# A change to a kernel

A Trainium2 kernel in Tile. Each change is traced through the code before it is run; then its result is given, and at the end why.

## The inputs

From the reference program:

~~~python
kernel_name = 'mk_adj_preln_d4_adj_64_060e91'
~~~

The reference program's inputs, by name, type and shape:

~~~text
x: float32 [4096, 64]
adj: float32 [4096, 4096]
L0_gnn_W: float32 [64, 64]
L0_gnn_b: float32 [64]
L0_gnn_scale: float32 []
L0_gnn_Wq: float32 [64, 64]
L0_gnn_bq: float32 [64]
L0_gnn_scale_q: float32 []
L0_gnn_Wk: float32 [64, 64]
L0_gnn_bk: float32 [64]
L0_gnn_scale_k: float32 []
L0_gnn_att_bias: float32 []
L0_gnn_att_scale: float32 []
L1_gnn_weight: float32 [64, 64]
L1_gnn_bias: float32 [64]
L2_gnn_t: float32 [1]
L3_gnn_W: float32 [64, 128]
~~~

## The kernel

This version passes the check below. Parts that the changes do not touch are left out, as marked.

~~~python
import random
from collections import deque
from contextlib import ExitStack
from types import SimpleNamespace
import concourse.bass as bass
import concourse.tile as tile
from concourse import mybir
from concourse.masks import make_identity
from concourse._compat import with_exitstack
F32 = mybir.dt.float32
BF16 = mybir.dt.bfloat16
FP8 = mybir.dt.float8e4
FP16 = mybir.dt.float16
I16 = mybir.dt.int16
AF = mybir.ActivationFunctionType
GUESS, SHARE = 515594453.0, 0.0624625
ALU = mybir.AluOpType
AX = mybir.AxisListType
I32 = mybir.dt.int32
PSUM = bass.MemoryType.PSUM
N = 4096
D = 64
P = 128
NT = N // P
IB = 512
NIB = N // IB
CI = IB // P
CG = 2
NG = NT // CG
QUAD = P // NT
EPS = 1e-5
MAX_NEIGH = 100
LANES = 2
KEPT = P - LANES
UP, STEP = 2.0**23, 2.0**11
V_B, V_BQK, V_BIAS, V_SC = 0, D, 3 * D, 4 * D
NV = 4 * D + 5
W_L, W_QK, W_1, W_X = 0, D, 3 * D, 4 * D
NW = 5 * D
# ... lines 40 to 49 left out
):
    nc = tc.nc
    cpool = ctx.enter_context(tc.tile_pool(name="const", bufs=1))
    vec = cpool.tile([P, NV], F32, name="vec")
# ... lines 54 to 56 left out
    w_sb = cpool.tile([P, NW], F32, name="w_sb")
    wxn_sb = cpool.tile([P, 2, D], F32, name="wxn_sb")
    def weights_in():
        for s in range(2):
            nc.sync.dma_start(out=w_sb[s * D : (s + 1) * D, :], in_=wts)
    def more_in():
        for s in range(2):
            half = slice(s * D, (s + 1) * D)
            nc.sync.dma_start(out=wxn_sb[half, 0, :], in_=wts[:, W_X : W_X + D])
            nc.sync.dma_start(out=wxn_sb[half, 1, :], in_=wnb[0:D, 0:D])
    one = cpool.tile([P, 1], F32, name="one")
    nc.vector.memset(one, 1.0)
    eps = cpool.tile([P, 1], F32, name="eps")
    nc.vector.memset(eps, EPS)
    eps_up = cpool.tile([P, 1], F32, name="eps_up")
    nc.vector.memset(eps_up, EPS / UP / UP)
    ident = cpool.tile([P, P], F32, name="ident")
    make_identity(nc, ident)
    fold = cpool.tile([P, D], F32, name="fold")
    nc.vector.tensor_tensor(fold, ident[:, 0:D], ident[:, D:P], ALU.add)
    after = cpool.tile([P, P], BF16, name="after")
    beyond = cpool.tile([P, P], BF16, name="beyond")
    pair = cpool.tile([P, NT], BF16, name="pair")
    apart = cpool.tile([P, P], BF16, name="apart")
    later = cpool.tile([P, P], BF16, name="later")
    lane = cpool.tile([P, 2 * NT - 1], BF16, name="lane")
    part = cpool.tile([P, QUAD], BF16, name="part")
    exp_s = cpool.tile([P, 3], F32, name="exp_s")
    nc.scalar.activation(exp_s, scal[:, 0:3], AF.Exp)
    tried = cpool.tile([P, 1], F32, name="tried")
    nc.scalar.activation(tried, exp_s[:, 0:1], AF.Sqrt)
    att_a = cpool.tile([P, 1], F32, name="att_a")
    att_c = cpool.tile([P, 1], F32, name="att_c")
# ... lines 90 to 92 left out
    UNIT = 2.0 ** (127 - MAX_NEIGH)
    level = cpool.tile([P, 2], F32, name="level")
# ... lines 95 to 97 left out
    turn_v = cpool.tile([P, 1], F32, name="turn_v")
    odd = cpool.tile([P, NIB * NT], F32, name="odd")
    nc.gpsimd.memset(odd, 0.0)
    def bc(col, r):
        return col.unsqueeze(2).to_broadcast([P, r, D])
    def over_rows(v, r):
        return v.unsqueeze(1).to_broadcast([P, r, v.shape[-1]])
    def model(general):
        sfx = "_g" if general else ""
        stack = ExitStack()
        def pool(name, bufs, on=stack, **kw):
            return on.enter_context(tc.tile_pool(name=name + sfx, bufs=bufs, **kw))
        HR = 8
        ROWS = ((16, 16), (0, 16))
        main = pool("main", 1)
        x_sb = main.tile([P, NT, D], F32, name="x_sb" + sfx)
        rdegs = main.tile([P, NT], F32, name="rdegs" + sfx)
        def rows_in(gr):
            r0, n = ROWS[gr]
            for r in range(r0, r0 + n, HR):
                rows = slice(r, r + HR)
                nc.sync.dma_start(out=x_sb[:, rows, :], in_=x[:, rows, :])
# ... lines 120 to 126 left out
        def get_mask(mp, ib):
            masks[ib] = mp.tile([P, NT, IB], FP8, name=f"mask{ib}{sfx}")
        loaded = [0]
        def load_masks(n):
            while n and not general and loaded[0] < len(todo) and todo[loaded[0]][0] in masks:
                ib, g = todo[loaded[0]]
                nc.gpsimd.dma_start(out=masks[ib][:, g * CG : (g + 1) * CG, :], in_=adjt[ib, g])
                loaded[0] += 1
                n -= 1
        EARLY = 4
        CHECKED = 3
        ATTS = 2 if general else 6
        parts = pool("parts", 1)
        s2a = parts.tile([P, NT, 2, D], FP16, name="s2a" + sfx)
        apart_m = {0: parts.tile([P, QUAD, IB], FP8, name="apart_m0" + sfx)}
# ... lines 142 to 146 left out
        epi = pool("epi", 1)
# ... lines 148 to 152 left out
        ck = None if general else pool("ck", 1, l0)
        kpool = pool("kpool", 1, l0)
        fb = kpool.tile([P, NT, D], F32, name="fb" + sfx)
        kt = kpool.tile([P, NT // 2, P], F32, name="kt" + sfx)
        def rows_tile(name, tag, on=epi, bufs=1, dtype=F32):
            return on.tile([P, CI, D], dtype, tag=name, name=f"{name}{tag}{sfx}", bufs=bufs)
        def small(name, tag, on=epi, n=CI):
            return on.tile([P, n], F32, tag=name, name=f"{name}{tag}{sfx}")
        def evacuated(ib, acc, layer, scale=None, vector=False, third=False):
            on, bufs = (epi, 1) if third or layer == 0 else (evac, 2)
            asb = on.tile([P, IB], F32, tag="asb", name=f"asb{layer}_{ib}{sfx}", bufs=bufs)
            if scale is None:
                nc.scalar.copy(asb, acc)
            elif vector:
                nc.vector.tensor_scalar(asb, acc, scale, None, ALU.mult)
            elif isinstance(scale, float):
                nc.scalar.activation(asb, acc, AF.Copy, scale=scale)
            else:
                nc.scalar.activation(asb, acc, AF.Identity, scale=scale)
            return asb
        def turned(asb, b, tag, adding=False):
            shape = (P, CI, D if adding else P)
            if b is None:
                pt = pm.tile(list(shape), F32, tag="pr", name=f"pt{tag}{sfx}")
# ... lines 177 to 184 left out
            return pt
        def halves_added(to, asb, pt, scale=None):
            v = asb.rearrange("p (c i) -> p c i", c=CI)
            if scale is None:
                nc.scalar.copy(v, pt)
            else:
                for c in range(CI):
                    nc.scalar.activation(
                        v[:, c, :], pt[:, c, :], AF.Copy, scale=scale[:, c : c + 1]
                    )
            yield
            nc.gpsimd.tensor_tensor(to, v[:, :, 0:D], v[:, :, D:P], ALU.add)
            yield
        def split(h, s2, rows, steps=2):
            nc.gpsimd.tensor_scalar(s2[:, rows, 0, :], h, 1.0 / STEP, None, ALU.mult)
            for _ in range(steps):
                yield
            nc.vector.scalar_tensor_tensor(
                s2[:, rows, 1, :], s2[:, rows, 0, :], -STEP, h, ALU.mult, ALU.add
            )
        def rsqrt(v, tag, on=epi, n=CI, key=""):
            y, a = (small(f"rs_{a}{key}", tag, on, n) for a in "ya")
            nc.vector.tensor_scalar(
                y.bitcast(I32), v.bitcast(I32), -0.5, 1597463007.0, ALU.mult, ALU.add
            )
            for _ in range(3):
                nc.gpsimd.tensor_tensor(a, y, y, ALU.mult)
                nc.gpsimd.tensor_tensor(a, a, v, ALU.mult)
                nc.gpsimd.tensor_scalar(a, a, -0.5, 1.5, ALU.mult, ALU.add)
                nc.gpsimd.tensor_tensor(y, y, a, ALU.mult)
            return y
        def norm(rows, h, tag, table, up=UP, by_act=False):
            xr = x_sb[:, rows, :]
            st, va = small("st", tag), small("va", tag)
            sq = rows_tile("sq", tag)
            if by_act:
                for c in range(CI):
                    nc.scalar.activation(
                        sq[:, c, :], xr[:, c, :], AF.Copy, scale=-1.0 / D,
                        accum_out=st[:, c : c + 1],
                    )
# ... lines 226 to 228 left out
            yield
            xc = rows_tile("xc", tag)
            nc.gpsimd.tensor_tensor(xc, xr, bc(st, CI), ALU.add)
            yield
            if by_act:
                for c in range(CI):
                    nc.scalar.activation(
                        sq[:, c, :], xc[:, c, :], AF.Square, accum_out=va[:, c : c + 1]
                    )
            else:
                nc.scalar.activation(sq, xc, AF.Square)
                yield
                nc.vector.tensor_reduce(va, sq, AX.X, ALU.add)
            if table:
                yield
                rs = small("rs", tag)
                nc.scalar.activation(
                    rs, va, AF.Sqrt, bias=eps if up == 1.0 else eps_up, scale=1.0 / D / up / up
                )
                yield
                nc.vector.reciprocal(rs, rs)
            else:
                nc.vector.tensor_scalar(va, va, 1.0 / D / up / up, EPS / up / up, ALU.mult, ALU.add)
                rs = rsqrt(va, tag)
                yield
                yield
                yield
            h = xc if h is None else h
            if by_act:
                for c in range(CI):
                    nc.scalar.activation(
                        h[:, c, :], xc[:, c, :], AF.Relu, scale=rs[:, c : c + 1]
                    )
            else:
                nc.vector.scalar_tensor_tensor(h, xc, 0.0, bc(rs, CI), ALU.max, ALU.mult)
            yield
            return h
        jobs = deque()
        def push(job, lag):
            jobs.append([job, lag])
        def step():
            for job in list(jobs):
                if job[0] is not None and next(job[0], jobs) is jobs:
                    job[0] = None
                job[1] -= 1
                if job[1] > 0:
                    break
            while jobs and jobs[0][0] is None and jobs[0][1] <= 0:
                jobs.popleft()
        ready = {}
        def need(layer, t):
            while t // CI not in ready.setdefault(layer, set()):
                assert jobs
                step()
        def drain():
            while jobs:
                step()
        def block(ib):
            return slice(ib * CI, (ib + 1) * CI)
        def load(stream, ib, g, name):
            at = stream.tile([P, CG, IB], F32, tag="at", name=f"{name}_{ib}_{g}{sfx}")
            nc.sync.dma_start(out=at, in_=adjt[ib, g])
            return at
        checks = deque(() if general else range(NIB * NT))
        more = []
        def lane_of(ib, n):
            return masks[ib][KEPT + n : KEPT + n + 1, :, :]
        def apart_rows(ib, n):
            return apart_m[ib // QUAD][n * NT : (n + 1) * NT, ib % QUAD, :]
        def taken(ib):
            for n in range(LANES):
                nc.sync.dma_start(out=apart_rows(ib, n), in_=lane_of(ib, n))
        fetched = deque()
        def fetch(tiles):
            if not checks:
                return
            k = checks.popleft()
            ib, t = divmod(k, NT)
            if tiles == 2 and k % 2 == 0:
                checks.popleft()
                at = more[0].tile([P, CG, IB], F32, tag="ckw", name=f"ckw_{k}", bufs=more[1])
                nc.sync.dma_start(out=at, in_=adjt[ib, t // CG])
            else:
                at = ck.tile([P, IB], F32, tag="ck", name=f"ck_{k}", bufs=CHECKED)
                nc.sync.dma_start(out=at, in_=adjt[ib, t // CG][:, t % CG, :])
            fetched.append((k, at))
        AHEAD = 3
        def check(tiles=1):
            for _ in range(1 if tiles == 1 else AHEAD - len(fetched)):
                fetch(tiles)
            if fetched:
                k, at = fetched.popleft()
                nc.vector.scalar_tensor_tensor(
                    at, at, 0.0, at, ALU.not_equal, ALU.not_equal, accum_out=odd[:, k : k + 1]
                )
# ... lines 324 to 327 left out
        pp = pool("pp0", 2, l0, space=PSUM)
# ... lines 329 to 335 left out
        brow = pro.tile([P, 3 * D], BF16, name="brow" + sfx)
        ones = pro.tile([P, P], BF16, name="ones" + sfx)
        nc.vector.memset(ones, 1.0)
        def bias_rows():
            v = vec[:, V_B : V_B + 3 * D]
            sel = pro.tile([P, 3], F32, name="sel" + sfx)
            high = pro.tile([P, 3 * D], BF16, name="high" + sfx)
            left, part = (
                pro.tile([P, 3 * D], F32, name=f"brow_{a}{sfx}") for a in ("left", "part")
            )
            total = pro.tile([P, 3 * D], F32, name="brow_sum" + sfx)
# ... lines 347 to 356 left out
        class Listing:
            HOP, TURN, TRIALS = 0.15, 0.12, 2500
            def __init__(self):
                self.parts = []
            def add(self, engine, us, emit, *after, takes=(), frees=None, at=0.0, form=None):
                part = SimpleNamespace(
                    engine=engine, us=us, emit=emit, after=after, takes=takes, frees=frees, at=at,
                    form=form, n=len(self.parts), then=[], place=None,
                )
                for q in after:
                    q.then.append(part)
                self.parts.append(part)
                return part
# ... lines 370 to 425 left out
        def root(y, a, tag):
            z, q = (small(f"n{b}{tag}", "", pro, a.shape[1]) for b in "zq")
            nc.vector.tensor_scalar(
                z.bitcast(I32), a.bitcast(I32), 0.5, GUESS, ALU.mult, ALU.add
            )
            for share, to in ((SHARE, z), (0.25, y)):
                nc.vector.reciprocal(q, z)
                nc.vector.scalar_tensor_tensor(q, q, share, a, ALU.mult, ALU.mult)
                nc.vector.tensor_tensor(to, q, z, ALU.add)
        tables, flats = [], []
        TURN = ("pm", "pa")
        def turn_tile(part, name, shape=(P, CI, P)):
            on, tag = (pm, "pr") if part.place == "pm" else (pa0, "pa")
            return on.tile(list(shape), F32, tag=tag, name=name + sfx)
        def before0(todo, gr, bias):
            v = SimpleNamespace()
            r0, R = ROWS[gr]
            HALF = range(R // HR)
            K, HK = R // 2, HR // 2
            lead = gr == 0
            def add(engine, us, emit, *after, **kw):
                return todo.add(engine, us, emit, *after, **kw)
            def rows(u):
                return slice(r0 + u * HR, r0 + (u + 1) * HR)
            def of(u, n=1):
                return slice(u * HR * n, (u + 1) * HR * n)
            def buffer(tag, name, shape):
                return pro.tile(shape, F32, tag=f"{tag}{gr}", name=f"{name}{gr}{sfx}")
            def numbers(name, n=1):
                return small(f"{name}{gr}", "", pro, R * n)
            def begin(_):
                v.st, v.va = numbers("st"), numbers("va")
                v.xc, v.sq = buffer("A", "xc", [P, R, D]), buffer("B", "sq", [P, R, D])
            def mean(u):
                def emit(_):
                    if u == 0:
                        begin(_)
                    nc.vector.tensor_reduce(v.st[:, of(u)], x_sb[:, rows(u), :], AX.X, ALU.add)
                return emit
            def scaled(_):
                nc.vector.tensor_scalar(v.st, v.st, -1.0 / D, None, ALU.mult)
            def centred(u):
                return lambda _: nc.vector.tensor_tensor(
                    v.xc[:, of(u), :], x_sb[:, rows(u), :], bc(v.st[:, of(u)], HR), ALU.add
                )
            def squared(to, frm, part):
                return lambda _: nc.scalar.activation(
                    getattr(v, to)[:, part, :], getattr(v, frm)[:, part, :], AF.Square
                )
            def variance(u):
                return lambda _: nc.vector.tensor_reduce(
                    v.va[:, of(u)], v.sq[:, of(u), :], AX.X, ALU.add
                )
            def rooted(_):
                v.rs = numbers("rs")
                nc.scalar.activation(v.rs, v.va, AF.Sqrt, bias=eps, scale=1.0 / D)
            def inverted(_):
                nc.vector.reciprocal(v.rs, v.rs)
            def normed(u):
                return lambda _: nc.vector.scalar_tensor_tensor(
                    v.xc[:, of(u), :], v.xc[:, of(u), :], 0.0, bc(v.rs[:, of(u)], HR),
                    ALU.max, ALU.mult,
                )
# ... lines 489 to 500 left out
            def turned_half(frm, u, name):
                def emit(part):
                    frm_rows = frm(u)
                    pt = turn_tile(part, f"pt_{name}{gr}_{u}", (P, HR // 2, P))
                    for k in range(HR // 2):
                        nc.tensor.transpose(
                            pt[:, k, :],
                            frm_rows[:, 2 * k : 2 * k + 2, :].rearrange("p c d -> p (c d)"), ident,
                        )
                    setattr(v, f"pt{name}{u}", pt)
                return emit
            def laid(to, u, name):
                def emit(_):
                    if to is None:
                        into = kt[:, r0 // 2 : (r0 + R) // 2, :]
                    else:
                        if not hasattr(v, to):
                            setattr(v, to, buffer("B", to, [P, K, P]))
                        into = getattr(v, to)
                    nc.scalar.copy(into[:, u * HK : (u + 1) * HK, :], getattr(v, f"pt{name}{u}"))
                return emit
            def across(frm, name, needs, to, waits=()):
                done = []
                for u in HALF:
                    t = add("PE", 0.7, turned_half(frm, u, name), *needs[u], takes=TURN)
                    done.append(add("ACT", 0.6, laid(to, u, name), t, *waits, frees=t))
                return done
            ht = across(lambda u: v.xc[:, of(u), :], "h", [[x] for x in xn], "ht")
            def product(frm, pairs, n, first, start, name):
                w = n * D
                sets = K if n == 1 else HK
                def emit(_):
                    if start:
                        v.ps = ppro.tile([P, CG, IB], F32, tag="ps", name=f"ps_{name}{gr}{sfx}")
# ... lines 535 to 559 left out
            def h_out(u):
                def emit(_):
                    if not hasattr(v, "t"):
                        v.t = buffer("A", "t", [P, 2, K, D])
                    k = slice(u * HK, (u + 1) * HK)
                    nc.scalar.copy(
                        v.t[:, :, k, :], v.ps.rearrange("p s (k d) -> p s k d", d=D)[:, :, k, :]
                    )
                return emit
# ... lines 569 to 572 left out
            def times(name, frm, n):
                def emit(_):
                    sg = numbers(f"sg{name}", n)
                    nc.scalar.activation(sg, getattr(v, frm)[:, :, :, 0], AF.Sigmoid)
                    setattr(v, f"sg{name}", sg)
                return emit
            def squares(name, frm, buf, n, j):
                def emit(_):
                    if j == 0:
                        setattr(v, f"sq{name}", buffer(buf, f"sq{name}", [P, R * n, D]))
                    part = slice(j * HR, (j + 1) * HR)
                    nc.scalar.activation(
                        getattr(v, f"sq{name}")[:, part, :], getattr(v, frm + "f")[:, part, :],
                        AF.Square,
                    )
                return emit
            def time_sums(name, n, scales):
                def emit(_):
                    tm, t2 = numbers(f"tm{name}", n), numbers(f"t2{name}", n)
                    sg = getattr(v, f"sg{name}")
                    for j in range(n):
                        nc.vector.tensor_scalar(
                            tm[:, j::n], sg[:, j::n], exp_s[:, scales + j : scales + j + 1], 1.1,
                            ALU.mult, ALU.add,
                        )
                    nc.vector.tensor_tensor(t2, tm, tm, ALU.mult)
                    setattr(v, f"tm{name}", tm)
                    setattr(v, f"t2{name}", t2)
                return emit
            def norms(name, n, j):
                def emit(_):
                    if j == 0:
                        setattr(v, f"rr{name}", numbers(f"rr{name}", n))
                    part = slice(j * HR, (j + 1) * HR)
                    nc.vector.tensor_reduce(
                        getattr(v, f"rr{name}")[:, part], getattr(v, f"sq{name}")[:, part, 1:D],
                        AX.X, ALU.add,
                    )
                return emit
            def ratio(name, n):
                def emit(_):
                    rr, t2 = getattr(v, f"rr{name}"), getattr(v, f"t2{name}")
                    nc.vector.tensor_scalar(rr, rr, 1e-8, None, ALU.max)
                    nc.vector.reciprocal(rr, rr)
                    nc.vector.scalar_tensor_tensor(t2, t2, -1.0, rr, ALU.add, ALU.mult)
                    root(rr, t2, f"{name}{gr}")
                return emit
            def factors(name, frm, buf, n, scales, frm_parts, waits):
                def flat(_):
                    setattr(v, frm + "f", flatten(getattr(v, frm)))
                    times(name, frm + "t", n)(_)
                def flatten(t):
                    if n == 1:
                        setattr(v, frm + "t", t)
                        return t.rearrange("p s k d -> p (s k) d")
                    setattr(v, frm + "t", t.rearrange("p u s k d -> p (u s) k d"))
                    return t.rearrange("p u s k d -> p (u s k) d")
# ... lines 630 to 641 left out
            def by_half(a):
                return a.rearrange("p (k s) d -> p s k d", s=2)
            def h_rows(u):
                def emit(_):
                    k = slice(u * HK, (u + 1) * HK)
                    rr = v.rrh.rearrange("p (s k) -> p s k", s=2)[:, :, k]
                    nc.vector.tensor_tensor(
                        by_half(fb[:, rows(u), :]), v.t[:, :, k, :],
                        rr.unsqueeze(3).to_broadcast([P, 2, HK, D]), ALU.mult,
                    )
                return emit
            def h_times(u):
                def emit(_):
                    k = slice(u * HK, (u + 1) * HK)
                    nc.scalar.copy(
                        fb[:, rows(u), 0].rearrange("p (k s) -> p s k", s=2),
                        v.tmh.rearrange("p (s k) -> p s k", s=2)[:, :, k],
                    )
                return emit
# ... lines 661 to 664 left out
            def q_out(u):
                def emit(_):
                    if u == 0:
                        v.tq = buffer("C", "tq", [P, len(HALF), 2, 2 * HK, D])
                    nc.scalar.copy(v.tq[:, u].rearrange("p s k d -> p s (k d)"), v.ps)
                return emit
            for u in HALF:
                pairs = [(k, u * HK + k) for k in range(HK)]
                qs.append(
                    add(
                        "PE", 1.3, product("hq", pairs, 2, W_QK, True, f"q{u}"), hq[u], *tq,
                        takes=("ps",),
                    )
# ... lines 678 to 680 left out
            def qk_rows(u, j, engine):
                def emit(_):
                    if j == 1 and u == 0:
                        v.kr = buffer("A", "kr", [P, R, D])
                    part = slice(u * 2 * HR, (u + 1) * 2 * HR)
                    r3 = v.rrq[:, part].rearrange("p (s k j) -> p s k j", s=2, j=2)[:, :, :, j]
                    to = v.kr[:, of(u), :] if j else q_sb[:, rows(u), :]
                    engine.tensor_tensor(
                        by_half(to),
                        v.tq[:, u].rearrange("p s (k j) d -> p s k j d", j=2)[:, :, :, j, :],
                        r3.unsqueeze(3).to_broadcast([P, 2, HK, D]), ALU.mult,
                    )
                return emit
            def qk_times(u, j):
                def emit(_):
                    part = slice(u * 2 * HR, (u + 1) * 2 * HR)
                    to = v.kr[:, of(u), :] if j else q_sb[:, rows(u), :]
                    nc.scalar.mul(
                        to[:, :, 0].rearrange("p (k s) -> p s k", s=2),
                        v.tmq[:, part].rearrange("p (s k j) -> p s k j", s=2, j=2)[:, :, :, j],
                        (-1.0, 1.0)[j],
                    )
                return emit
# ... lines 704 to 707 left out
            for u in reversed(HALF):
# ... lines 709 to 712 left out
                fq[u] = add("ACT", 0.23, qk_times(u, 0), q)
            ktd = across(lambda u: v.kr[:, of(u), :], "k", [[x] for x in krw], None)
            return hw, fq, ktd
        def count_constants():
            tmp = epi.tile([P, 2, P], F32, tag="sup", name="tri")
            tri, diag = tmp[:, 0, :], tmp[:, 1, :]
            nc.gpsimd.memset(tri, 1.0)
            nc.gpsimd.affine_select(
                out=tri,
                in_=tri,
                compare_op=ALU.is_gt,
                fill=0.0,
                base=0,
                pattern=[[-1, P]],
                channel_multiplier=1,
            )
            nc.gpsimd.memset(part, 0.0)
            nc.gpsimd.memset(beyond, 0.0)
            nc.gpsimd.memset(pair, 0.0)
            nc.gpsimd.memset(apart, 0.0)
            nc.gpsimd.memset(later, 0.0)
            own = float(MAX_NEIGH * 128)
            for n in range(LANES):
                at = slice(n * NT, (n + 1) * NT)
                eye = ident[at, at]
                nc.gpsimd.tensor_scalar(pair[at, :], eye, 1.0, None, ALU.mult)
                nc.gpsimd.tensor_scalar(apart[at, at], eye, own, None, ALU.mult)
                if n > 0:
                    nc.gpsimd.tensor_scalar(apart[at, 0:NT], eye, -128.0, None, ALU.mult)
                yield
            yield
            yield
            nc.vector.tensor_scalar(diag, ident, float(MAX_NEIGH * 128), None, ALU.mult)
            nc.vector.scalar_tensor_tensor(after, tri, -128.0, diag, ALU.mult, ALU.add)
            nc.vector.memset(after[:, KEPT:P], 0.0)
            for q in range(QUAD):
                lanes = slice(q * NT, (q + 1) * NT)
                nc.gpsimd.tensor_scalar(beyond[lanes, lanes], tri[lanes, lanes], 1.0, None, ALU.mult)
                for n in range(LANES):
                    nc.gpsimd.tensor_scalar(
                        later[lanes, n * NT : (n + 1) * NT], tri[lanes, lanes], -128.0, None, ALU.mult
                    )
                nc.vector.memset(part[lanes, q : q + 1], 1.0)
            nc.vector.memset(lane, 0.0)
            nc.vector.memset(lane[:, NT - 1 : NT], 1.0)
        stream0 = pool("stream0", 1, l0) if general else None
        spare, turn = [], [0]
        edge = [False]
        qts = {}
        def queries_turned(ib, pt):
            for k in range(CI // 2):
                c = ib * CI + 2 * k
                nc.tensor.transpose(
                    pt[:, k, :], q_sb[:, c : c + 2, :].rearrange("p c d -> p (c d)"), ident
                )
        def queries_laid(ib, pt):
            qt = work.tile([P, IB], F32, tag="qt", name=f"qt_{ib}{sfx}", bufs=2)
            to = qt.rearrange("p (k c i) -> p k c i", k=CI // 2, c=2)
            for c in range(2):
                for s in range(2):
                    nc.scalar.copy(
                        to[s * D : (s + 1) * D, :, c, :], pt[c * D : (c + 1) * D, 0 : CI // 2, :]
                    )
            qts[ib] = qt
        def queries(ib):
            for _ in range(3):
                yield
            while not edge[0]:
                yield
            pt = pm.tile([P, CI, P], F32, tag="pr", name=f"pq_{ib}{sfx}")
            queries_turned(ib, pt)
            yield
            queries_laid(ib, pt)
        def rows0(ib, asb):
# ... lines 787 to 793 left out
            sup = rows_tile("sup", tag)
# ... lines 795 to 800 left out
            nc.vector.scalar_tensor_tensor(inn, sq[:, :, 0], -2.0, inn, ALU.mult, ALU.add)
            nc.vector.scalar_tensor_tensor(inn, inn, -1.0, inn, ALU.mult, ALU.max)
            nc.vector.tensor_scalar(inn, inn, 1e-8, None, ALU.max)
            rs = rsqrt(inn, tag)
            nc.gpsimd.tensor_tensor(sup, sup, bc(rs, CI), ALU.mult)
            nc.gpsimd.tensor_tensor(x_sb[:, rows, :], x_sb[:, rows, :], sup, ALU.add)
            yield
            yield
            yield
            yield
            h = yield from norm(rows, None, tag, False)
            yield from split(h, s2a, rows, 4 if ib < 2 else 2)
            ready.setdefault(1, set()).add(ib)
# ... lines 814 to 816 left out
        def scores(ib, g):
            turn[0] = (turn[0] + 1) % 3
            on = spare[0] if spare and turn[0] == 0 else pp
            ps = on.tile([P, CG, IB], F32, tag="pp", name=f"ps_{ib}_{g}{sfx}")
            for c in range(CG):
                half = slice(c * D, (c + 1) * D)
                nc.tensor.matmul(
                    ps[:, c, :], kt[half, g, :], qts[ib][half, :], start=True, stop=True
                )
            return ps
        def att_tile(ib, g):
            return work.tile(
                [P, CG, IB], F32, tag="att", name=f"att_{ib}_{g}{sfx}", bufs=ATTS
            )
        def sigmoids(ps, to=None):
            to = ps if to is None else to
            nc.scalar.activation(to, ps, AF.Sigmoid, bias=att_c, scale=att_a)
            return to
        def masked(ib, g, frm, att):
            mask = masks[ib][:, g * CG : (g + 1) * CG, :]
            if general:
                at = load(stream0, ib, g, "at0")
                nc.vector.tensor_tensor(att, frm, at, ALU.mult)
                nc.vector.tensor_scalar(mask, at, 0.0, None, ALU.not_equal, saturate=False)
            else:
                nc.vector.tensor_tensor(att, frm, mask, ALU.mult)
        def gather(acc, lhs, g, rhs, at):
            for c in range(CG):
                t = g * CG + c
                nc.tensor.matmul(
                    acc[c * D : (c + 1) * D, :], lhs[:, t, :], rhs[:, c, :],
                    start=(at == 0), stop=(at == NG - 1), skip_group_check=True,
                )
        def first_rows_and_block():
# ... lines 851 to 863 left out
            def turn_q(ib):
                def emit(part):
                    v.pt[ib] = turn_tile(part, f"pq_{ib}")
                    queries_turned(ib, v.pt[ib])
                return emit
# ... lines 869 to 876 left out
            def make_room(_):
                v.acc = pa0.tile([P, IB], F32, tag="pa", name=f"acc0_{last}{sfx}")
# ... lines 879 to 887 left out
                def emit_scores(_, tile=tile):
                    tile.ps = scores(tile.ib, tile.g)
                def emit_sigmoids(_, tile=tile):
                    tile.att = sigmoids(tile.ps, att_tile(tile.ib, tile.g))
                def emit_masked(_, tile=tile):
                    masked(tile.ib, tile.g, tile.att, tile.att)
                    if tile.ib != last:
                        v.att.append((tile.ib, tile.g, tile.att))
                def emit_gather(_, tile=tile):
                    gather(v.acc, fb, tile.g, tile.att, v.at)
                    v.at += 1
# ... lines 899 to 912 left out
            v.idle = pp.tile([P, CG, IB], F32, tag="pp", name="idle" + sfx)
# ... lines 914 to 930 left out
        with tc.manual_schedule():
# ... lines 932 to 941 left out
            def on():
                step()
                next(asking, None)
# ... lines 945 to 948 left out
            LEAVING = {100: 3, 104: 2, 108: 1, 112: 0}
            for size in sizes:
# ... lines 951 to 967 left out
                for ib, g, att in late:
                    at = done % NG
                    if at == 0:
                        acc = pa0.tile([P, IB], F32, tag="pa", name=f"acc0_{ib}{sfx}")
# ... lines 972 to 986 left out
        fa = parts_b.tile([P, NT, D], F32, name="fa" + sfx)
        if not general:
            s2b = parts_b.tile([P, NT, 2, D], FP16, name="s2b")
            more[:] = pool("ck2", 1), 4
        evac = pool("evac", 1)
        apart_m[1] = parts_b.tile([P, QUAD, IB], FP8, name="apart_m1" + sfx)
        apart_s = parts_b.tile([P, 2 * D], FP16, name="apart_s" + sfx)
# ... lines 994 to 996 left out
        def bank(b, name, shape=(P, IB)):
            return banks.tile(list(shape), F32, tag=f"bank{b}", name=name + sfx)
        COUNTS = (0, 1, 2, 5, 6)
        SUMS = (2, 5, 6, 0, 1)
        sums_begun = [0]
        def next_sum(layer, ib):
            sums_begun[0] += 1
            return bank(SUMS[(sums_begun[0] - 1) % len(SUMS)], f"acc{layer}_{ib}")
        def flagged(flag):
# ... lines 1006 to 1014 left out
            pf = pm.tile([P, CI], F32, tag="pr", name="pf")
# ... lines 1016 to 1018 left out
        def rows1(ib, asb):
# ... lines 1020 to 1023 left out
            pt = pm.tile([P, CI, D], F32, tag="pr", name=f"pr{tag}{sfx}")
# ... lines 1025 to 1038 left out
        def chunks_counted(quad, meanwhile):
            pc = bank(3 + quad, f"many{quad}")
            for t in range(NT):
                for q in range(QUAD):
                    nc.tensor.matmul(
                        pc[q * NT : (q + 1) * NT, :], lane[:, NT - 1 - t : 2 * NT - 1 - t],
                        masks[quad * QUAD + q][:, t, :],
                        start=(t == 0), stop=(t == NT - 1), skip_group_check=True,
                    )
                if t in meanwhile:
                    meanwhile[t]()
                if t % 8 == 0:
                    step()
            many[quad] = work1.tile([P, IB], BF16, name=f"many{quad}{sfx}")
            nc.scalar.copy(many[quad], pc)
        def weights_scaled():
            wn = wxn_sb[:, 1, :]
            size = work1.tile([P, D], F32, name="wn_size")
# ... lines 1057 to 1066 left out
            EXP = 2.0**23
# ... lines 1068 to 1077 left out
        def degrees_of(quad):
            pd = pm.tile([P, CI, QUAD], F32, tag="pr", name=f"pd_{quad}")
# ... lines 1080 to 1086 left out
            to = rdegs[:, rows].rearrange("p (s c) -> p s c", s=QUAD)
            nc.vector.tensor_scalar(to, pd.rearrange("p c s -> p s c"), 1.0, None, ALU.max)
            nc.vector.reciprocal(rdegs[:, rows], rdegs[:, rows])
            nc.vector.tensor_scalar(rdegs[:, rows], rdegs[:, rows], turn_v, None, ALU.mult)
        def both(s2, t):
            return s2[:, t, :, :].rearrange("p k d -> p (k d)")
        GROUPS = ((0, 1), (2, 3), (4, 5), (6, 7))
        MOST = 120.0
        many, turns = {}, [0]
        def given_back(ib):
            for n in range(LANES):
                nc.sync.dma_start(out=lane_of(ib, n), in_=apart_rows(ib, n))
        def numbered(quad):
            pn = bank(COUNTS[turns[0] % len(COUNTS)], f"pn_{quad}")
            turns[0] += 1
            nc.tensor.matmul(
                pn, beyond, many[quad], start=True, stop=False, skip_group_check=True
            )
            for q in range(QUAD):
                nc.tensor.matmul(
                    pn[q * NT : (q + 1) * NT, :], pair, apart_m[quad][:, q, :],
                    start=False, stop=q == QUAD - 1, skip_group_check=True,
                )
            two = work1.tile([P, LANES, IB], FP8, tag="two", name=f"two_{quad}{sfx}")
            nc.vector.tensor_scalar(two[:, 0, :], pn, MOST, None, ALU.min, saturate=False)
            nc.vector.scalar_tensor_tensor(
                two[:, 1, :], pn, MOST, two[:, 0, :], ALU.min, ALU.subtract,
                saturate=False,
            )
            for q in range(QUAD):
                rows = slice(q * NT, (q + 1) * NT)
                for n in range(LANES):
                    queue = nc.scalar if n and quad == 0 and q < 2 else nc.sync
                    queue.dma_start(
                        out=lane_of(quad * QUAD + q, n).bitcast(F32),
                        in_=two[rows, n, :].bitcast(F32),
                    )
        def features_apart():
            for n in range(LANES):
                nc.sync.dma_start(
                    out=apart_s[n * NT : (n + 1) * NT, :],
                    in_=s2a[KEPT + n : KEPT + n + 1, :, :, :].rearrange("p t k d -> p t (k d)"),
                )
        def counted(units):
            cnts = []
            for ib, t in units:
                cnt = bank(COUNTS[turns[0] % len(COUNTS)], f"cnt_{ib}_{t}")
                turns[0] += 1
                by, what = after, masks[ib][:, max(t, 0), :]
                if t < 0:
                    by, what = apart, apart_m[ib // QUAD][:, ib % QUAD, :]
                nc.tensor.matmul(cnt, by, what, start=True, stop=True, skip_group_check=True)
                cnts.append(cnt)
            for cnt, (ib, t) in zip(cnts, units):
                if t < 0:
                    lanes = slice(ib % QUAD * NT, (ib % QUAD + 1) * NT)
                    nc.tensor.matmul(
                        cnt, later[lanes, :], many[ib // QUAD][lanes, :],
                        start=False, stop=True, skip_group_check=True,
                    )
            return cnts
        def weights(units, cnts, k):
            ws = []
            for s, (cnt, (ib, t)) in enumerate(zip(cnts, units)):
                w = work1.tile([P, IB], I16, tag=f"w{s}", name=f"w_{ib}_{t}{sfx}", bufs=2)
                if s == 1 or (s == 3 and k % 8 == 1):
                    nc.vector.tensor_scalar(w, cnt, 0.0, None, ALU.max)
                else:
                    nc.scalar.activation(w, cnt, AF.Relu)
                ws.append(w.bitcast(BF16))
            return ws
        with tc.manual_schedule():
            accs = {}
            def products(units, ws):
                for (ib, t), w in zip(units, ws):
                    if t == NT - 1:
                        accs[ib] = bank(3 + ib % 2, f"acc1_{ib}")
                    need(1, max(t, 0))
                    nc.tensor.matmul(
                        accs[ib], apart_s if t < 0 else both(s2a, t), w,
                        start=(t == NT - 1), stop=False, skip_group_check=True,
                    )
                    if t < 0:
                        push(rows1(ib, evacuated(ib, accs[ib], 1, level[:, 0:1], False, ib % 2)), 5)
                        if general:
                            drain()
            def giving(blocks):
                for ib in blocks:
                    yield
                    given_back(ib)
            bank(COUNTS[-1], "unused")
            nc.gpsimd.memset(apart_s[LANES * NT : P, :], 0.0)
            nc.gpsimd.memset(apart_m[1][LANES * NT : P, :, :].bitcast(I32), 0)
            def all_taken(blocks):
                for ib in blocks:
                    taken(ib)
            if general:
                all_taken(range(QUAD))
            scaling = iter(()) if general else weights_scaled()
            scaled = lambda: next(scaling, None)
            wide = lambda: check(2)
            for _ in range(AHEAD):
                fetch(2)
            chunks_counted(0, {
                0: wide, 2: scaled, 8: wide, 10: scaled,
                16: lambda: all_taken(range(QUAD, NIB)), 18: scaled, 22: wide,
            })
            chunks_counted(1, {4: lambda: numbered(0), 16: wide, 24: wide})
            if general:
                drain()
                numbered(1)
            else:
                for quad in range(NIB // QUAD):
                    push(degrees_of(quad), 3)
            late, k, moved = None, 0, False
            for blocks in GROUPS:
                units = [(ib, t) for t in reversed(range(-1, NT)) for ib in blocks]
                for at in range(0, len(units), CI):
                    now = units[at : at + CI]
                    cnts = counted(now)
                    ws = weights(now, cnts, k)
                    if late is not None:
                        products(*late)
                    late = now, ws
                    if k % 5 % 2 == 0 and k >= 4:
                        check(2)
                    k += 1
                    step()
                    if k == 4 and not general:
                        numbered(1)
                    if not moved and len(ready.get(1, ())) == NIB:
                        features_apart()
                        moved = True
                assert moved
                if not general:
                    push(giving(blocks), 2)
            products(*late)
# ... lines 1224 to 1227 left out
        if general:
            stream2 = pool("stream2", 2, l2)
            own_sb = epi2.tile([P, NT, D], F32, name="own" + sfx)
            v_sb3 = epi2.tile([P, NT, D], F32, name="v3" + sfx)
        SKEW = 4
        made, beats, often = [0], [0], [True, False]
        def beat():
            step()
            beats[0] += 1
            if beats[0] == NIB * NT // 4 + 24:
                often[:] = [True, True, False]
            if often[beats[0] % len(often)]:
                check(2)
        def product(acc, ib, t, s2, layer):
            need(layer, t)
            nc.tensor.matmul(
                acc, both(s2, t), masks[ib][:, t, :],
                start=(t == 0), stop=(t == NT - 1), skip_group_check=True,
            )
            made[0] += 1
            if made[0] % 4 == 0:
                beat()
        def products23(acc, ib, ts, s2, rows32, layer):
            if general:
                for g in range(NG):
                    gather(acc, rows32, g, load(stream2, ib, g, f"at{layer}"), g)
            for t in () if general else ts:
                product(acc, ib, t, s2, layer)
        def sums(layer, s2, rows32, done, lead, split):
            begun = {}
            for n in range(0 if general else split + SKEW * (lead - 1)):
                for ib in range(lead):
                    t = n - SKEW * ib
                    if t == 0:
                        begun[ib] = next_sum(layer, ib)
                    if 0 <= t < split:
                        product(begun[ib], ib, t, s2, layer)
            for ib in range(NIB):
                if ib in begun:
                    acc = begun[ib]
                    products23(acc, ib, list(range(split, NT)), s2, rows32, layer)
                else:
                    acc = next_sum(layer, ib)
                    products23(acc, ib, list(range(NT)), s2, rows32, layer)
                done(ib, acc)
                if general:
                    drain()
        sums_level = 1.0 / UP if general else level[:, 1:2]
        def rows2(ib, acc):
# ... lines 1277 to 1295 left out
            h3 = rows_tile("sup", tag)
# ... lines 1297 to 1304 left out
            ht = epi2.tile([P, CI // 2, P], F32, tag="ht", name=f"ht{tag}{sfx}")
# ... lines 1306 to 1343 left out
        def last_rows3(ib, acc):
            own = own_sb if general else fa
            H = CI // 2
            asbs = [
                on.tile([P, IB], F32, tag="asb", name=f"asb3_{ib}_{u}{sfx}", bufs=bufs)
                for u, (on, bufs) in enumerate(((epi, 1), (evac, 2)))
            ]
            half = slice(0, H * P)
            if general:
                nc.scalar.activation(asbs[0][:, half], acc[:, half], AF.Copy, scale=sums_level)
            else:
                nc.scalar.activation(asbs[0][:, half], acc[:, half], AF.Identity, scale=sums_level)
            nc.vector.tensor_scalar(
                asbs[1][:, half], acc[:, H * P :], sums_level, None, ALU.mult
# ... lines 1358 to 1362 left out
            for u in range(2):
                rows = slice(ib * CI + u * H, ib * CI + (u + 1) * H)
                pt = bank(3 + u, f"pt3_{ib}_{u}", (P, H, D))
                for c in range(H):
                    nc.tensor.matmul(
                        pt[:, c, :], asbs[u][:, c * P : (c + 1) * P], fold, start=True, stop=True
                    )
                for c in range(H):
                    t = ib * CI + u * H + c
                    nc.vector.scalar_tensor_tensor(
                        y[:, u * H + c, :], pt[:, c, :], rdegs[:, t : t + 1], own[:, t, :],
                        ALU.mult, ALU.add,
                    )
                part = y[:, u * H : (u + 1) * H, :]
                nc.vector.scalar_tensor_tensor(part, part, 0.0, x_sb[:, rows, :], ALU.max, ALU.add)
            nc.scalar.dma_start(out=out[:, block(ib), :], in_=y)
        def degrees(ib):
            pd = bank(3, f"pdg_{ib}", (P, CI))
            for g in range(NG):
                at = load(stream2, ib, g, "atd")
                for c in range(CI):
                    for d in range(CG):
                        nc.tensor.matmul(
                            pd[:, c : c + 1], at[:, d, c * P : (c + 1) * P], one,
                            start=(g == 0 and c == 0 and d == 0), stop=(g == NG - 1 and d == CG - 1),
                            skip_group_check=True,
                        )
            to = rdegs[:, block(ib)]
            nc.vector.tensor_scalar(to, pd, 1.0, None, ALU.max)
            nc.vector.reciprocal(to, to)
            nc.vector.tensor_scalar(to, to, turn_v, None, ALU.mult)
        flag, any_odd = None, []
        with tc.manual_schedule():
            def done2(ib, acc):
                push(rows2(ib, acc), 6)
            def done3(ib, acc):
                nonlocal flag
                push(last_rows3(ib, acc) if ib == NIB - 1 else rows3(ib, acc), 4)
                if ib == NIB - 3 and not general:
                    flag = cpool.tile([1, 1], I32, name="flag")
                    push(flagged(flag), 1)
            sums(2, s2b, fa, done2, 4, 24)
            if general:
                for ib in range(NIB):
                    degrees(ib)
            often[:] = [True, False, False]
            sums(3, s2a, v_sb3, done3, 4, 28)
            drain()
        l2.close()
        stack.close()
        return any_odd
    any_odd = model(False)
    with tc.If(any_odd[0] > 0):
        model(True)
def kernel(
    x, adj, L0_gnn_W, L0_gnn_b, L0_gnn_scale, L0_gnn_Wq, L0_gnn_bq, L0_gnn_scale_q,
    L0_gnn_Wk, L0_gnn_bk, L0_gnn_scale_k, L0_gnn_att_bias, L0_gnn_att_scale,
    L1_gnn_weight, L1_gnn_bias, L2_gnn_t, L3_gnn_W,
):
# ... lines 1422 to 1424 left out
    def arr(a):
        return np.asarray(a)
# ... lines 1427 to 1434 left out
    arrays = {
        "x_dram": arr(x).reshape(NT, P, D).transpose(1, 0, 2),
        "adjt_dram": arr(adj).reshape(NIB, IB, NG, CG, P).transpose(0, 2, 4, 3, 1),
        "vecs_dram": np.concatenate([arr(v).reshape(-1) for v in vecs]).reshape(1, NV),
        "wts_dram": np.concatenate(
# ... lines 1440 to 1447 left out
    arrays = {k: np.ascontiguousarray(v) for k, v in arrays.items()}
    nc = bacc.Bacc("TRN2", target_bir_lowering=False, num_devices=1)
    args = [
        nc.dram_tensor(k, v.shape, mybir.dt.from_np(v.dtype), kind="ExternalInput").ap()
        for k, v in arrays.items()
    ]
    args.append(nc.dram_tensor("out_dram", (P, NT, D), F32, kind="ExternalOutput").ap())
# ... lines 1455 to 1460 left out
~~~

## The check

Each version is built for the chip and then run in the instruction-level simulator with its race detector on. The run must end, and the outputs must be finite and agree with the reference within bounds. A version can fail by a data race, a semaphore race, a deadlock, NaN or inf, wrong values, a read of memory that it has not written, or a refusal by the build. The simulator fills memory that was never written with NaN and refuses most reads of bytes that still belong to an earlier tile. Tile gives a tile its slot at its first write; tiles of one tag take their slots in the order in which the code first writes them, while other ready work may be reordered; a deadlock over slots is found when the kernel is built. The race detector takes semaphore waits and drains, with what follows from them, as order. Queue order serves between TensorE's matmuls and transposes, except in the row-tile case below; on another engine it does not order a compute instruction's write after an earlier compute instruction's read, whatever the distance. It also counts as data races, when nothing orders them, two engines on one PSUM bank and 32-partition quadrant, reads included; two matmuls from different row tiles of one tiling mode into one bank and quadrant; and two Pool instructions in which different Q7 cores both read or both write the same 16 partitions, the cores being counted from each operand's start partition. A wait on an engine's compute instruction covers its earlier compute instructions. Most reads of SBUF or PSUM bytes last written under another tensor's name are refused, padding included.

## Change 1, to the kernel above

~~~diff
--- before.py
+++ after.py
@@ -254,13 +254,7 @@
                 yield
                 yield
             h = xc if h is None else h
-            if by_act:
-                for c in range(CI):
-                    nc.scalar.activation(
-                        h[:, c, :], xc[:, c, :], AF.Relu, scale=rs[:, c : c + 1]
-                    )
-            else:
-                nc.vector.scalar_tensor_tensor(h, xc, 0.0, bc(rs, CI), ALU.max, ALU.mult)
+            nc.vector.scalar_tensor_tensor(h, xc, 0.0, bc(rs, CI), ALU.max, ALU.mult)
             yield
             return h
         jobs = deque()
@@ -727,34 +721,40 @@
                 channel_multiplier=1,
             )
             nc.gpsimd.memset(part, 0.0)
-            nc.gpsimd.memset(beyond, 0.0)
-            nc.gpsimd.memset(pair, 0.0)
-            nc.gpsimd.memset(apart, 0.0)
-            nc.gpsimd.memset(later, 0.0)
+            yield
+            yield
+            yield
             own = float(MAX_NEIGH * 128)
+            nc.vector.tensor_scalar(diag, ident, own, None, ALU.mult)
+            nc.vector.scalar_tensor_tensor(after, tri, -128.0, diag, ALU.mult, ALU.add)
+            for q in range(QUAD):
+                lanes = slice(q * NT, (q + 1) * NT)
+                nc.vector.memset(part[lanes, q : q + 1], 1.0)
+            nc.vector.memset(lane, 0.0)
+            nc.vector.memset(lane[:, NT - 1 : NT], 1.0)
+            for to in (beyond, pair, apart, later):
+                yield
+                nc.gpsimd.memset(to, 0.0)
+            for q in range(QUAD):
+                at = slice(q * NT, (q + 1) * NT)
+                yield
+                nc.gpsimd.tensor_scalar(beyond[at, at], after[at, at], -128.0, None, ALU.is_equal)
+                for n in range(LANES):
+                    to = slice(n * NT, (n + 1) * NT)
+                    yield
+                    nc.gpsimd.tensor_scalar(later[at, to], after[at, at], 0.0, None, ALU.min)
             for n in range(LANES):
                 at = slice(n * NT, (n + 1) * NT)
                 eye = ident[at, at]
+                yield
                 nc.gpsimd.tensor_scalar(pair[at, :], eye, 1.0, None, ALU.mult)
+                yield
                 nc.gpsimd.tensor_scalar(apart[at, at], eye, own, None, ALU.mult)
                 if n > 0:
+                    yield
                     nc.gpsimd.tensor_scalar(apart[at, 0:NT], eye, -128.0, None, ALU.mult)
-                yield
-            yield
-            yield
-            nc.vector.tensor_scalar(diag, ident, float(MAX_NEIGH * 128), None, ALU.mult)
-            nc.vector.scalar_tensor_tensor(after, tri, -128.0, diag, ALU.mult, ALU.add)
-            nc.vector.memset(after[:, KEPT:P], 0.0)
-            for q in range(QUAD):
-                lanes = slice(q * NT, (q + 1) * NT)
-                nc.gpsimd.tensor_scalar(beyond[lanes, lanes], tri[lanes, lanes], 1.0, None, ALU.mult)
-                for n in range(LANES):
-                    nc.gpsimd.tensor_scalar(
-                        later[lanes, n * NT : (n + 1) * NT], tri[lanes, lanes], -128.0, None, ALU.mult
-                    )
-                nc.vector.memset(part[lanes, q : q + 1], 1.0)
-            nc.vector.memset(lane, 0.0)
-            nc.vector.memset(lane[:, NT - 1 : NT], 1.0)
+            yield
+            nc.gpsimd.memset(after[:, KEPT:P], 0.0)
         stream0 = pool("stream0", 1, l0) if general else None
         spare, turn = [], [0]
         edge = [False]
@@ -1149,7 +1149,7 @@
             ws = []
             for s, (cnt, (ib, t)) in enumerate(zip(cnts, units)):
                 w = work1.tile([P, IB], I16, tag=f"w{s}", name=f"w_{ib}_{t}{sfx}", bufs=2)
-                if s == 1 or (s == 3 and k % 8 == 1):
+                if s == 3 or (s == 1 and k % 7 == 1):
                     nc.vector.tensor_scalar(w, cnt, 0.0, None, ALU.max)
                 else:
                     nc.scalar.activation(w, cnt, AF.Relu)
@@ -1188,8 +1188,8 @@
             for _ in range(AHEAD):
                 fetch(2)
             chunks_counted(0, {
-                0: wide, 2: scaled, 8: wide, 10: scaled,
-                16: lambda: all_taken(range(QUAD, NIB)), 18: scaled, 22: wide,
+                0: wide, 2: scaled, 8: wide, 12: lambda: all_taken(range(QUAD, NIB)),
+                20: scaled, 28: scaled,
             })
             chunks_counted(1, {4: lambda: numbered(0), 16: wide, 24: wide})
             if general:
@@ -1208,7 +1208,7 @@
                     if late is not None:
                         products(*late)
                     late = now, ws
-                    if k % 5 % 2 == 0 and k >= 4:
+                    if k % 7 in (0, 2, 4) and k >= 4:
                         check(2)
                     k += 1
                     step()
@@ -1405,7 +1405,7 @@
             if general:
                 for ib in range(NIB):
                     degrees(ib)
-            often[:] = [True, False, False]
+            often[:] = [True, False]
             sums(3, s2a, v_sb3, done3, 4, 28)
             drain()
         l2.close()
~~~

### Trace

1. The diff, hunk by hunk.
- `norm`: the ACT Relu branch under `by_act` goes, and the DVE `scalar_tensor_tensor(h, xc, 0.0, bc(rs, CI), ...)` always runs. It touches `xc`, `rs`, `h`.
- `count_constants`: `after` is built first, then `beyond`, `later`, `pair` and `apart` on Pool with yields. `beyond` and `later` now read `after` instead of `tri`. Columns 126 and 127 of `after` are cleared last, on Pool.
- `weights`: the DVE/ACT share of tags `w0..w3` changes.
- `chunks_counted(0, ...)`: one `wide` fewer, `all_taken` at 12, `scaled` at 2, 20, 28.
- Main loop of layer 1: checks on `k % 7 in (0, 2, 4)`.
- Layer 3: `often` becomes `[True, False]`.

2. `norm`. `xc` is [P, 4, 64], `rs` is [P, 4], and `bc(rs, 4)` is [P, 4, 64]. `max(xc, 0) * rs` equals `Relu(xc * rs)` because `rs` is positive. The non-`by_act` branch already used this line with the same operands, all in SBUF at partition 0. The yields are unchanged. In place on `xc` it is an identical access pattern, so no partial overlap arises. This closes.

3. Are the values of `beyond` and `later` still right? `affine_select` keeps 1.0 where p - i > 0. `after` is then -128 for p > i, 12800 at p = i, and 0 above. In bf16, -128 is exact, and 12800 = 25 * 512 is exact. `is_equal -128.0` gives 1 for p > i, which is `tri`. `min 0.0` gives -128 for p > i, 0 on the diagonal and above, which is `tri * -128`. For q = 0 the block is [0:32, 0:32]; for q = 1 [32:64, 32:64]; for q = 3 [96:128, 96:128].

4. The q = 3 block includes columns 126 and 127. Are they already zero when read? The only clear is `nc.gpsimd.memset(after[:, KEPT:P], 0.0)` after the last yield, behind every read in trace order. So `beyond[127, 126]` sees -128 and becomes 1, as before. The final contents of all constants match the old version.

5. Does each target have its zero background first? `for to in (beyond, pair, apart, later)` clears all four before the q loop. `apart[at, at]` and `apart[at, 0:NT]` for n = 1 are disjoint columns 32..63 and 0..31. `part` is cleared on Pool before the DVE ones, and `lane` is cleared and set on DVE. Nothing is lost.

6. Pool cores. `memset(later)` from partition 0 puts partitions 32..47 on core 2; `later[32:64, ...]` counts from its start and puts them on core 0. These overlap in bytes, so a wait is needed. They are a tracked write after write through one tile, and Tile makes the semaphore. `later` at q = 0 already depends on that memset, which is the last of the four, so its wait covers all four. The final clear of `after` at partition 96 uses core 6, while the `later` reads of the q = 3 block used core 0; this too is a tracked write after read on one tile. The Trainium skill's GPSIMD page says Pool program order is no barrier between cores and that a semaphore wait is; Tile is what supplies it here. No untracked raw access pattern is involved.

7. Operand legality. Pool takes bf16 SBUF in and bf16 SBUF out, with `is_equal` and `min` and an immediate. No PSUM is touched. Partition starts are 0, 32, 64, 96. Closed.

8. `tri` and `diag` live in `epi` tag "sup" with one slot, shared with `rows0`. Their last read is now after three yields; the old one came after the two loop yields and two more, plus the q loop. The slot is released earlier, so there is no new slot cycle.

9. The stretched generator. Yields: 3 + 4 + 4 * 3 + 2 + 3 + 1 = 25, against 4 before. `lane`, `after` (uncleared), and `part` are ready after 3. `beyond` and `pair` are first read in `numbered(0)` at t = 4 of `chunks_counted(1)`; `apart`, `later` and the cleared `after` in `counted`. From the start of `chunks_counted(0)` only 4 steps (t = 0, 8, 16, 24) and one more precede `numbered(0)`. So about 20 steps must come in layer 0. Layer 0 has 128 tiles of (ib, g), and `on()` steps per item of its main loop. The line that pushes `count_constants` is left out. An early push closes this; a late one would let `numbered` read too early.

10. `weights`. At k = 1, s = 1 and s = 3 go to DVE; at k = 2 only s = 3; at k = 16, 66 % 4 = 2 units remain, so s is 0 or 1. Both engines compute max(cnt, 0) into I16 from an fp32 PSUM bank, as both did before. Two engines read different banks: `COUNTS` rotates through five distinct ones for four units. Slots are per tag with two buffers, and a change of writer is tracked.

11. `all_taken` at t = 12. The only step between t = 12 and the old t = 16 is at t = 16, after `meanwhile[16]`. So the same jobs have run. `masks[4..7]` are not filled by those steps in any printed line, and `apart_m[1]` rows 64..127 are cleared before. `taken` writes rows 0..63. Good.

12. `scaled` is still called three times, now crossing steps at t = 8, 16, and then 24. `turn_v` is first read in `degrees_of`, pushed after `chunks_counted(1)`. Its body is partly left out, including any `pr` PSUM tile held over a yield.

13. Check budget. Old loop: k from 4 to 67 gives 39 checks; new: 4, then 24 over 7..62, then 63, 65, 67, so 28. One `wide` is dropped as well: 12 fewer. Layer 3: beats 66..87 gave 8 and now 66..86 give 11, then beat 88 (256 // 4 + 24) sets `[True, True, False]`. The net is 9 fewer wide checks, up to 18 chunks. By the `flagged` push, near beat 112, the total past layer 0 is 2 + 2 + 28 + 32 + 11 + 17 = 92 wide ones, up to 184 chunks. That leaves about 72 of 256 for layer 0, where its checks are unprinted, or for `flagged`. `odd` is zeroed, so a missing check would not alter the values for a 0/1 mask; whether `flagged` asserts or finishes the rest is left out.

14. Buffers: `AHEAD` 3 with `ckw` 4 and `ck` 3 is unchanged, and `len(fetched)` stays at most 3. No new slot pressure.

15. Weighing. No printed line yields a certain fault. The riskiest new access is `numbered(0)` reading `beyond` after a generator of 25 yields; the many steps of layer 0 make completion likely, with the push unseen. The next risk is the check budget in `flagged`. The final clear of `after` is closed by its trace place and the tracked dependency. The forecast is a pass.

Verdict before the run: it passes the check (chance of passing: 77 in 100).

### Result

The version passed the check. It also gave the right result on a Trainium2 chip.

## Why change 1 passed

A near version deadlocked:

~~~text
DeadlockException: Deadlock detected!
Tile sup0_6_1174 (needed by I-1187, InstTensorTensor from kernel.py::196) is waiting for a slot of tag 'sup' of pool 'epi' (bufs=1); all of that tag's slots are held by tri_978.
Tile ck_9_1284 (needed by I-1285, InstDMACopy from kernel.py::307) is waiting for a slot of tag 'ck' of pool 'ck' (bufs=3); all of that tag's slots are held by ck_6_1205, ck_7_1249, ck_8_1273.
Tile ps_5_14_1266 (needed by I-1267, InstMatmult from kernel.py::822) is waiting for a slot of tag 'pp' of pool 'pp0' (bufs=2); all of that tag's slots are held by ps_5_11_1198, ps_5_13_1258.
[cut]
~~~

From that version to this one:

~~~diff
--- before.py
+++ after.py
@@ -723,36 +723,37 @@
             nc.gpsimd.memset(part, 0.0)
             yield
+            yield
+            yield
+            own = float(MAX_NEIGH * 128)
+            nc.vector.tensor_scalar(diag, ident, own, None, ALU.mult)
+            nc.vector.scalar_tensor_tensor(after, tri, -128.0, diag, ALU.mult, ALU.add)
+            for q in range(QUAD):
+                lanes = slice(q * NT, (q + 1) * NT)
+                nc.vector.memset(part[lanes, q : q + 1], 1.0)
+            nc.vector.memset(lane, 0.0)
+            nc.vector.memset(lane[:, NT - 1 : NT], 1.0)
             for to in (beyond, pair, apart, later):
+                yield
                 nc.gpsimd.memset(to, 0.0)
-                yield
-            own = float(MAX_NEIGH * 128)
+            for q in range(QUAD):
+                at = slice(q * NT, (q + 1) * NT)
+                yield
+                nc.gpsimd.tensor_scalar(beyond[at, at], after[at, at], -128.0, None, ALU.is_equal)
+                for n in range(LANES):
+                    to = slice(n * NT, (n + 1) * NT)
+                    yield
+                    nc.gpsimd.tensor_scalar(later[at, to], after[at, at], 0.0, None, ALU.min)
             for n in range(LANES):
                 at = slice(n * NT, (n + 1) * NT)
                 eye = ident[at, at]
+                yield
                 nc.gpsimd.tensor_scalar(pair[at, :], eye, 1.0, None, ALU.mult)
                 yield
                 nc.gpsimd.tensor_scalar(apart[at, at], eye, own, None, ALU.mult)
-                yield
                 if n > 0:
+                    yield
                     nc.gpsimd.tensor_scalar(apart[at, 0:NT], eye, -128.0, None, ALU.mult)
-                    yield
-            nc.vector.tensor_scalar(diag, ident, own, None, ALU.mult)
-            nc.vector.scalar_tensor_tensor(after, tri, -128.0, diag, ALU.mult, ALU.add)
-            nc.vector.memset(after[:, KEPT:P], 0.0)
-            for q in range(QUAD):
-                lanes = slice(q * NT, (q + 1) * NT)
-                nc.vector.memset(part[lanes, q : q + 1], 1.0)
-            yield
-            nc.vector.memset(lane, 0.0)
-            nc.vector.memset(lane[:, NT - 1 : NT], 1.0)
-            for q in range(QUAD):
-                lanes = slice(q * NT, (q + 1) * NT)
-                nc.gpsimd.tensor_scalar(beyond[lanes, lanes], tri[lanes, lanes], 1.0, None, ALU.mult)
-                yield
-                for n in range(LANES):
-                    nc.gpsimd.tensor_scalar(
-                        later[lanes, n * NT : (n + 1) * NT], tri[lanes, lanes], -128.0, None, ALU.mult
-                    )
-                    yield
+            yield
+            nc.gpsimd.memset(after[:, KEPT:P], 0.0)
         stream0 = pool("stream0", 1, l0) if general else None
         spare, turn = [], [0]
~~~

The fragile place is the slot of `tmp` in `count_constants`: `tri` and `diag` are halves of a tile with tag "sup" in `epi`. `rows_tile("sup", tag)` in `rows0` uses that tag too, with `bufs=1`. A `sup` tile can take the slot only once every access to `tri` is finished. The tag, pool and single slot come from the code; that a tile takes its slot at its first write is Tile's rule.

Here the last access is `nc.vector.scalar_tensor_tensor(after, tri, -128.0, diag, ALU.mult, ALU.add)`, after three yields. The 22 later yields hold no read of `tri`: `beyond` and `later` are derived from `after`, with `is_equal -128.0` and `min 0.0`. Its columns 126 and 127 are cleared only after the final yield, so those reads still see the full triangle.

The near version read `tri[lanes, lanes]` for `beyond` and `later` to the end of the generator, its last read behind 22 yields. Its message says `sup0_6_1174` waits for tag 'sup', bufs=1, held by `tri_978`: `rows0` of block 6 wrote its `sup` while reads of `tri` were still to come. The waits on `ck` and `pp` are likely consequences. The kernel before the change read `tri` last behind four yields, which protected it.

The trace in hindsight. Step 8 decided it: it found the shared one-slot tag and the earlier last read. Steps 3 and 4 show that reading `after` keeps the values. The recounts hold: 25 yields against 4, 39 checks against 28, 92 wide checks by beat 112. Steps 9 and 13 rested on left-out lines (the push of `count_constants`, layer 0's checks, `flagged`), and step 14's `len(fetched)` bound on layer 0's unprinted fetches. The pass shows no fault from these in the built schedule, and the chip run gave the right result. Step 15 ranked the read of `beyond` in `numbered(0)` as riskiest; the near run points to the slot of step 8.

To carry over. When yields are added to a generator whose scratch tile shares a one-slot tag with later jobs, count the yields up to the scratch tile's last read, and check that work moved behind them reads another tile holding the same values.
